# A change to a kernel

A Trainium2 kernel in raw Bass. Each change is traced through the code before it is run; then its result is given, and at the end why.

## The inputs

From the reference program:

~~~python
kernel_name = 'mk_adj_resnorm_d4_adj_r2_0249e4'
~~~

The reference program's inputs, by name, type and shape:

~~~text
x: float32 [8, 1024, 128]
adj: float32 [1024, 1024]
L0_gnn_weight: float32 [128, 128]
L0_gnn_bias: float32 [128]
L1_gnn_q: float32 [128, 128]
L1_gnn_k: float32 [128, 128]
L1_gnn_v: float32 [128, 128]
L2_gnn_g_w: float32 [257]
L2_gnn_g_b: float32 []
L2_gnn_weight: float32 [128, 128]
L2_gnn_bias: float32 [128]
L3_gnn_weight: float32 [3, 1, 128, 128]
L3_gnn_bias: float32 [1, 1, 128]
~~~

## The kernel

This version passes the check below. Parts that the changes do not touch are left out, as marked.

~~~python
import concourse.bass as bass
from concourse import mybir
from contextlib import ExitStack
import numpy as np
F32 = mybir.dt.float32
F16 = mybir.dt.float16
U32 = mybir.dt.uint32
ALU = mybir.AluOpType
ACT = mybir.ActivationFunctionType
AX = mybir.AxisListType
B, N, D = 8, 1024, 128
P = 128
C = N // P
HALF = 512
# ... lines 15 to 18 left out
X_UP = 16.0
# ... lines 20 to 31 left out
LN_ARG = (4, 4, 5, 4)
LN_LINKS = (5, 5, 6, 5)
# ... lines 34 to 57 left out
def adj_resnorm(nc, x, adj, adj_t, w_first, w2, w3, rows, out):
    ctx = ExitStack()
    with ctx:
# ... lines 61 to 67 left out
        a_hi = sb("a_hi", [P, C, N], F16)
        a_lo = sb("a_lo", [P, C, N], F16)
# ... lines 70 to 88 left out
        x0s = sb("x0s", [P, 2, C, D], F16)
# ... lines 90 to 99 left out
        xas = (sb("xa", [P, C, D]), sb("xb1", [P, C, D]))
        qT, kT, w0_sb, v_sb, m_sb = (xas[1][:, j] for j in range(5))
        x2s = sb("x2s", [P, 2, C, D], F16)
# ... lines 103 to 123 left out
        row_bufs.append(x2s[:].rearrange("p a c d -> p (a c d)").bitcast(F32))
        r0 = ps("r0", [P, N])
        r1 = ps("r1", [P, N])
        av = ps("av", [P, 3, HALF])
        m7 = ps("m7", [P, HALF])
        r2 = av[:].rearrange("p a n -> p (a n)")[:, 0:N]
# ... lines 130 to 133 left out
        names = ("w_in bc_in wq_in iu_ok x_in x1_in ident_ok const_ok m_cp w3_c m_mm w_max w_sum w_red w_ok wj_c "
# ... lines 135 to 137 left out
                 "s_mm th ex pm ph pl av_mm e1a e1a_c x2_hi sj_c e1b "
                 "sj_l xx_mm xb_c xb_ok y2_mm y2_hi y2_lo rr_mm p2_mm l2_c x3t_mm x3t_hi x3t_lo "
                 "r_mm r_hi r_lo p_mm p_cp u_mm u_ok t_mm q_ok q_hi q_lo o_mm fa f_c stored").split()
        names += [f"ln{k_}{end}" for k_ in range(4) for end in ("", "_r", "_v", "_a")]
        S = {n_: sem(n_) for n_ in names}
# ... lines 143 to 145 left out
        def half(h):
            return slice(h * HALF, (h + 1) * HALF)
        def chunk(c):
            return slice(c * P, (c + 1) * P)
        def half_chunks(h):
            return slice(h * C // 2, (h + 1) * C // 2)
        def is_first(i, n):
            return isinstance(i, int) and i == n
        def x0_of(b):
            return outb if b == 1 else x0
        def y2_src(b, h):
            if is_first(b, B - 1):
                return r1[:, half(h)]
            return r0[:, half(1)] if b in (0, B - 2) and h == 1 else m7[:]
# ... lines 160 to 162 left out
        def _(sp):
            for h in range(2):
                sp.dma_start(x0[:, half_chunks(h)], x[0][:, half_chunks(h)]).then_inc(S[("x_a", "x_b")[h]], 16)
# ... lines 166 to 189 left out
            for h, (first, end) in enumerate(END_PARTS):
                sp.wait_ge(S["ln3_v"], h + 1)
                sp.wait_ge(S["ln3_a"], B + h)
                sp.dma_start(out_v[B - 1][:, first:end], z_end.outb[:, first:end]).then_inc(S["stored"], 16)
            sp.wait_ge(S["stored"], 16 * (B + 1))
        @block.gpsimd
        def _(pool):
            nc.gpsimd.memset(ident[:], 0.0).then_inc(S["ident_ok"], 1)
            pool.wait_ge(S["ident_ok"], 1)
            nc.gpsimd.affine_select(out=ident[:], in_=ident[:], compare_op=ALU.not_equal, fill=1.0, base=0,
                                    pattern=[[-1, P]], channel_multiplier=1).then_inc(S["ident_ok"], 1)
            nc.gpsimd.memset(minus_half[:], -0.5).then_inc(S["ident_ok"], 1)
            pool.wait_ge(S["ident_ok"], 3)
            def inverse_root(dst, src):
                return nc.gpsimd.tensor_tensor(dst, src, minus_half[:, 0:src.shape[-1]], ALU.pow)
            def norm_root(k_, b):
                pool.wait_ge(S[f"ln{k_}"], LN_LINKS[k_] * b + LN_ARG[k_])
                inverse_root(small[:, k_, ROOT], small[:, k_, ARG]).then_inc(S[f"ln{k_}_r"], 1)
            def row_root(b):
                pool.wait_ge(S["e0_c"], row_links(b + 1))
                inverse_root(small[:, 4, ROOT], small[:, 4, ARG]).then_inc(S["norm_r"], 1)
            row_root(0)
            norm_root(0, 0)
            row_root(1)
            norm_root(0, 1)
            pool.wait_ge(S["deg_ok"], C)
            inverse_root(dis[:], deg[:]).then_inc(S["dis_ok"], 1)
            norm_root(1, 0)
            for i in range(1, B - 1):
                norm_root(2, i - 1)
                if i >= 2:
                    norm_root(3, i - 2)
                norm_root(1, i)
# ... lines 223 to 229 stand in the diff
            norm_root(3, B - 3)
            norm_root(3, B - 2)
            for h, part in enumerate(END_PARTS):
                hc = slice(*part)
                pool.wait_ge(S["ln3"], LN_LINKS[3] * (B - 1) + LN_ARG[3] * (h + 1))
                nc.gpsimd.tensor_tensor(small[:, END, ROOT, hc], small[:, END, ARG, hc], minus_half[:, hc],
                                        ALU.pow).then_inc(S["ln3_r"], 1)
        @block.scalar
        def _(act):
            def copy(dst, src, scale=1.0, **more):
                return nc.scalar.activation(dst, src, ACT.Copy, scale=scale, **more)
            def x0_hi(b):
                act.wait_ge(S["x_st"], 5 * (b + 1))
                copy(x0s[:, 0], x0_of(b)[:], xinv[:]).then_inc(S["x_hi"], 1)
            def first_x0_hi(h):
                act.wait_ge(S["x_st"], 5)
                copy(x0s[:, 0, half_chunks(h)], x0[:, half_chunks(h)], xinv[:]).then_inc(S["x_hi"], 1)
            for c in range(C):
                act.wait_ge(adj_in[c], 16)
                if c < C - 1:
                    copy(a_hi[:, c], adjT[:, c], ADJ_UP).then_inc(S["adj_hi"], 1)
                else:
                    for h in range(2):
                        copy(a_hi[:, c, half(h)], adjT[:, c, half(h)], ADJ_UP).then_inc(S["adj_hi"], 1)
                if c == 0:
                    first_x0_hi(0)
                    first_x0_hi(1)
                if c == 1:
                    act.wait_ge(S["m_mm"], 1)
                    copy(m_sb, m7[:, 2 * P:3 * P]).then_inc(S["m_cp"], 1)
            def scale_adj(first, last_):
                for c in range(first, last_):
                    act.wait_ge(S["adj_lo"], c + 1 if c < C - 1 else C + 1)
                    copy(adjT[:, c], adjT[:, c], LO_UP * P_UP).then_inc(S["adj_up"], 1)
            def degrees(first, last_):
                for c in range(first, last_):
                    act.wait_ge(row_in[c], 16)
                    copy(junk[:, c * N:(c + 1) * N] if c < C - 1 else last_junk, row_bufs[c % len(row_bufs)], accum_out=deg[:, c:c + 1]).then_inc(S["deg_ok"], 1)
            def bias_rows():
                act.wait_ge(S["bc_in"], 16)
                act.wait_ge(S["sc_ok"], 1)
                for c in range(C):
                    l_ = copy(b3_rows[:, c], b3_bc[:], root_deg[:, c:c + 1])
                l_.then_inc(S["b3_ok"], 1)
            def norm(k_, b, t, first, end=C):
                act.wait_ge(S[f"ln{k_}"], LN_LINKS[k_] * (b + 1))
                for j in range(first, end):
# ... lines 277 to 280 left out
            def copy_x2(b):
                act.wait_ge(S["ln1_v"], b + 1)
                act.wait_ge(S["ln1_a"], b + 1)
                if not is_first(b, 0):
                    act.wait_ge(S["y2_mm"], 2 * b)
                copy(x2s[:, 0], xas[b % 2][:], X_UP).then_inc(S["x2_hi"], 1)
            def y2_hi(b, h):
                act.wait_ge(S["y2_mm"], 2 * b + h + 1)
                copy(yT[:, 0, half(h)], y2_src(b, h), Y2_DOWN).then_inc(S["y2_hi"], 1)
            def x3t_hi(z, b, h):
                act.wait_ge(S["x3t_mm"], 2 * b + h + 1)
                copy(z.xq[:, 0, half(h)], z.acc[:, half(h)], X_UP).then_inc(S["x3t_hi"], 1)
            def r_hi(z, b, h):
                act.wait_ge(S["r_mm"], 2 * b + h + 1)
                for j in range(h * C // 2, (h + 1) * C // 2):
                    l_ = copy(z.gr[:, 0, chunk(j)], r2[:, chunk(j)], r_scale[:, j:j + 1])
                l_.then_inc(S["r_hi"], 1)
            def p_copy(z, b):
                act.wait_ge(S["p_mm"], b + 1)
                copy(z.pq[:], cd(z.acc[:]), R_DOWN * Q_DOWN).then_inc(S["p_cp"], 1)
            def q_hi(z, b, h):
# ... lines 302 to 304 left out
                for j in range(h * C // 2, (h + 1) * C // 2):
                    l_ = copy(z.xq[:, 0, chunk(j)], z.pq[:, j], q_scale[:, j:j + 1])
                l_.then_inc(S["q_hi"], 1)
            def y0_hi(b, h, src):
                act.wait_ge(S["y0_mm"], 2 * b + h + 1)
                copy(yT[:, 0, half(h)], src, Y0_DOWN).then_inc(S["y0_hi"], 1)
            def x1t_hi(b, src):
                for h in range(2):
                    act.wait_ge(S["x1t_mm"], 2 * b + h + 1)
                    copy(xts[b % 2][:, 0, half(h)], src[:, half(h)], X_UP).then_inc(S["x1t_hi"], 1)
            def g_hi(b, src):
                for h in range(2):
                    act.wait_ge(S["g_mm"], 2 * b + h + 1)
                    copy(gs[b % 2][:, 0, half(h)], src[:, half(h)], W_DOWN).then_inc(S["g_hi"], 1)
            def v_hi(b, src):
                for h in range(2):
                    act.wait_ge(S["v_mm"], 2 * b + h + 1)
                    copy(vhis[b % 2][:, half_chunks(h), 0:D], cd(src[:])[:, half_chunks(h)], W_DOWN).then_inc(S["v_hi"], 1)
            def v_scaled(b):
                act.wait_ge(S["v_hi"], 2 * (b + 1))
                copy(vhss[b % 2][:, :, 0:D], vhis[b % 2][:, :, 0:D], 1.0 / LO_UP).then_inc(S["v_s"], 1)
            def exponent(i, t):
# ... lines 327 to 331 left out
                nc.scalar.activation(att[:, s], dst[:], ACT.Tanh, scale=c_tanh).then_inc(S["th"], 1)
                act.wait_ge(S["th"], t8 + t + 1)
                nc.scalar.activation(att[:, s], att[:, s], ACT.Exp, scale=TANH_CAP).then_inc(S["ex"], 1)
            def p_hi_part(i, t):
# ... lines 336 to 339 left out
                copy(p_hi[:, s], att[:, s], 1.0 / LO_UP).then_inc(S["ph"], 1)
# ... lines 341 to 345 left out
            def start():
                scale_adj(0, 3)
                y0_hi(0, 0, r1[:, half(0)])
                y0_hi(0, 1, r1[:, half(1)])
                degrees(0, 3)
                x0_hi(1)
                for h in range(2):
                    act.wait_ge(S["dg_mm"], h + 1)
                    copy(d_hi[:, half(h)], r0[:, half(h)], 1.0 / ADJ_UP).then_inc(S["dg_hi"], 1)
# ... lines 355 to 362 left out
                y0_hi(1, 1, av[:, 2])
# ... lines 364 to 389 left out
                y2_hi(0, 0)
                x0_hi(2)
            def front(i):
                for t in range(C):
# ... lines 394 to 396 left out
                    if t == 5 and i < B - 1:
                        act.wait_ge(S["p0_mm"], 2 * (i + 1))
                        y2_hi(i - 1, 0)
                p_hi_part(i, C - 1)
            def back(i):
# ... lines 402 to 405 left out
                y2_hi(i - 1, 1)
# ... lines 407 to 409 left out
                y0_hi(i + 1, 0, r1[:, half(0)])
                norm(2, i - 1, x3, V_CHUNKS)
                if last:
                    norm(3, i - 2, outb, 0, C // 2)
                    act.wait_ge(S["o_mm"], 2 * (i - 1))
                for h in range(2):
                    x3t_hi(z_all, i - 1, h)
                y0_hi(i + 1, 1, r1[:, half(1)])
                r_hi(z_all, i - 1, 0)
                if last:
                    act.wait_ge(S["q_lo"], 2 * (i - 1))
                p_copy(z_all, i - 1)
                r_hi(z_all, i - 1, 1)
                for h in range(2):
                    row_squares(i + 1, h)
                norm(1, i, xas[i % 2], V_CHUNKS)
                q_hi(z_all, i - 1, 0)
                if last:
                    norm(3, i - 2, outb, C // 2)
                copy_x2(i)
                q_hi(z_all, i - 1, 1)
                norm(0, i + 1, xas[(i + 1) % 2], V_CHUNKS)
                x1t_hi(i + 1, r1)
                g_hi(i + 1, r2)
                v_hi(i + 1, r1)
                v_scaled(i + 1)
            start()
            back(1)
            for i in range(2, B - 1):
                front(i)
                back(i)
# ... lines 441 to 447 stand in the diff
                l_.then_inc(S["ln1_a"], 1)
# ... lines 449 to 459 stand in the diff
            act.wait_ge(S["p2_mm"], B - 1)
            for h in range(2):
                y2_hi(B - 1, h)
            act.wait_ge(S["o_mm"], 2 * (B - 2))
            for h in range(2):
                x3t_hi(z_all, B - 2, h)
            for h in range(2):
                r_hi(z_all, B - 2, h)
            act.wait_ge(S["q_lo"], 2 * (B - 2))
            p_copy(z_all, B - 2)
            norm(2, B - 1, z_end.x3, V_CHUNKS)
            for h in range(2):
                x3t_hi(z_end, B - 1, h)
            for h in range(2):
                r_hi(z_end, B - 1, h)
            p_copy(z_end, B - 1)
            q_hi(z_all, B - 2, 0)
            q_hi(z_all, B - 2, 1)
            norm(3, B - 3, outb, 0)
            for h in range(2):
                q_hi(z_end, B - 1, h)
            norm(3, B - 2, outb, 0)
            for h, (first, end) in enumerate(END_PARTS):
                act.wait_ge(S["ln3"], LN_LINKS[3] * (B - 1) + 2 * LN_ARG[3] + 1 + h)
                for j in range((first + end) // 2, end):
                    l_ = nc.scalar.activation(z_end.outb[:, j], z_end.outb[:, j], ACT.Identity,
                                              scale=small[:, END, ROOT, j:j + 1], bias=small[:, END, SHIFT, j:j + 1])
                l_.then_inc(S["ln3_a"], 1)
        @block.vector
        def _(dve):
            tt = nc.vector.tensor_tensor
            ts = nc.vector.tensor_scalar
            stt = nc.vector.scalar_tensor_tensor
# ... lines 493 to 500 left out
            def ln_arg(k_, b, cs=slice(0, C), at=None, before=0):
                ch = Count(dve, S[f"ln{k_}"], b, LN_ARG[k_])
                ch.base, ch.n = LN_LINKS[k_] * b + before, 1
                ch.wait()
                at = k_ if at is None else at
                st, sm = stats[:, at, cs], small[:, at, :, cs]
                me, mo = st[:, :, 0, 1], st[:, :, 1, 1]
                tt(sm[:, 0], me, mo, ALU.subtract)
                ch.mark(stt(sm[:, 2], st[:, :, 0, 2], 0.0 if k_ == 3 else D * EPS, st[:, :, 1, 2], ALU.add, ALU.add))
                stt(sm[:, 4], me, -1.0, mo, ALU.mult, ALU.subtract)
                ch.wait()
                if k_ == 3:
                    stt(sm[:, 1], sm[:, 0], 0.25, sm[:, 0], ALU.mult, ALU.mult)
                    ch.link(stt(sm[:, 3], sm[:, 2], 1.0 / D, eps_deg[:, cs], ALU.mult, ALU.add))
                    ch.mark(tt(sm[:, ARG], sm[:, 3], sm[:, 1], ALU.add))
                else:
                    ch.link(stt(sm[:, 1], sm[:, 0], 0.25, sm[:, 0], ALU.mult, ALU.mult))
                    if k_ == 2:
                        ch.link(stt(sm[:, 3], sm[:, 2], 1.0 / D, sm[:, 1], ALU.mult, ALU.add))
                        ch.mark(tt(sm[:, ARG], sm[:, 3], dis2[:, cs], ALU.mult))
                    else:
                        ch.mark(stt(sm[:, ARG], sm[:, 2], 1.0 / D, sm[:, 1], ALU.mult, ALU.add))
                ch.end()
            def shift(sm):
                return stt(sm[:, SHIFT], sm[:, 4], 0.5, sm[:, ROOT], ALU.mult, ALU.mult)
            def ln_begin(k_, b, src):
                ln_stats(k_, b, src)
                ln_arg(k_, b)
# ... lines 529 to 531 left out
            def ln_norm(k_, b, t):
                dve.wait_ge(S[f"ln{k_}"], LN_LINKS[k_] * (b + 1))
# ... lines 534 to 539 left out
            nc.vector.memset(x1T[:, 0, half(0)], 1.0)
            nc.vector.memset(vhis[0][:, :, D:D + 1], 1.0)
            nc.vector.memset(vhss[0][:, :, D:D + 1], 1.0 / LO_UP).then_inc(S["const_ok"], 1)
            def first_x0_max():
                for h in range(2):
                    dve.wait_ge(S[("x_a", "x_b")[h]], 16)
                    nc.vector.tensor_reduce(wmax[:, h:h + 1], x0[:, half_chunks(h)].rearrange("p c d -> p (c d)"), AX.X, ALU.max,
# ... lines 547 to 568 left out
            def first_x0_lo(h):
                hc = half_chunks(h)
                dve.wait_ge(S["x_hi"], h + 1)
                stt(x0s[:, 1, hc], x0[:, hc], xinv[:], x0s[:, 0, hc], ALU.mult, ALU.subtract).then_inc(S["x_lo"], 1)
            def x0_lo(b):
                dve.wait_ge(S["x_hi"], b + 2)
                stt(x0s[:, 1], x0_of(b)[:], xinv[:], x0s[:, 0], ALU.mult, ALU.subtract).then_inc(S["x_lo"], 1)
# ... lines 576 to 581 left out
            def weights_max(first, weights):
                for j, w in enumerate(weights, first):
# ... lines 584 to 589 left out
            def third_layer_weights():
# ... lines 591 to 594 left out
                ch.link(stt(w3c[:, 1], w3_sb[:, 2], 4.0, w3_sb[:, 1], ALU.mult, ALU.add))
# ... lines 596 to 599 left out
            def weights_scale(part, cs):
                n_ = cs.stop - cs.start
                dve.wait_ge(S["w_sum"], part + 1)
# ... lines 603 to 606 left out
            xw = X_UP * SUM_UP
            def first_coefs():
                ts(c_w0, wpow[:, 0:1], 1.0 / (ADJ_UP * Y0_DOWN * SUM_UP), None, ALU.mult)
                ts(c_tanh, wpow[:, 1:2], 1.0 / (X_UP * xw * W_DOWN * float(np.sqrt(float(D))) * TANH_CAP), None, ALU.mult)
# ... lines 611 to 614 left out
            def weights_split(*which):
# ... lines 616 to 618 left out
                for j in which:
                    w, hi, lo = parts[j]
                    w_ch.link(ts(hi, w, winv[:, j:j + 1], None, ALU.mult))
                    w_ch.mark(stt(lo, w, winv[:, j:j + 1], hi, ALU.mult, ALU.subtract))
            def gate_range():
# ... lines 624 to 627 left out
                ts(wjp[:, 3:4], wjp[:, 1:2], 1.0 / (X_UP * SJ_UP), None, ALU.mult)
# ... lines 629 to 634 left out
            def l2_coef():
                w_ch.link(ts(c_l2, wpow[:, 3:4], 1.0 / (X_UP * SUM_UP * ADJ_UP * Y2_DOWN), None, ALU.mult))
                w_ch.mark(ts(c_l2, c_l2, wr_gb[:, 0:1], None, ALU.mult))
            for c in range(C):
                parts = [slice(0, N)] if c < C - 1 else [half(0), half(1)]
                for n_, part in enumerate(parts):
                    dve.wait_ge(S["adj_hi"], c + 1 + n_)
                    stt(a_lo[:, c, part], adjT[:, c, part], ADJ_UP, a_hi[:, c, part], ALU.mult,
                        ALU.subtract).then_inc(S["adj_lo"], 1)
# ... lines 644 to 648 left out
            def row_scales():
                dve.wait_ge(S["dis_ok"], 1)
                tt(dis2[:], dis[:], dis[:], ALU.mult)
                stt(r_scale[:], dis[:], -R_DOWN, dis[:], ALU.mult, ALU.mult)
                stt(q_scale[:], dis[:], -1.0, dis[:], ALU.mult, ALU.mult)
# ... lines 654 to 657 left out
            def split_lo(dst, src, scale, hi, name, count):
                dve.wait_ge(S[name + "_hi"], count)
                stt(dst, src, scale, hi, ALU.mult, ALU.subtract).then_inc(S[name + "_lo"], 1)
            def y2_lo(b, h):
                split_lo(yT[:, 1, half(h)], y2_src(b, h), Y2_DOWN, yT[:, 0, half(h)], "y2", 2 * b + h + 1)
# ... lines 663 to 665 left out
            def sums(b):
# ... lines 667 to 669 left out
                ts(xb[:, 0], xs[:, 0:1].to_broadcast([P, P]), 1.0 / X_UP, None, ALU.mult)
# ... lines 671 to 677 left out
            def l2_rank_one(ch, z, b):
                ch.wait()
                for j in range(C):
                    l_ = stt(z.x3[:, j], tmp[:, 0], sig[:, j:j + 1], xas[b % 2][:, j], ALU.mult, ALU.add)
# ... lines 682 to 685 left out
            def l2_end(ch, z, b):
                dve.wait_ge(S["p2_mm"], b + 1)
                ch.link(stt(z.x3[:], cd(z.acc[:]), c_l2, z.x3[:], ALU.mult, ALU.add))
                ch.end()
            def x3t_lo(z, b, h):
                split_lo(z.xq[:, 1, half(h)], z.acc[:, half(h)], X_UP, z.xq[:, 0, half(h)], "x3t", 2 * b + h + 1)
            def r_lo(z, b, h):
                dve.wait_ge(S["r_hi"], 2 * b + h + 1)
                for j in range(h * C // 2, (h + 1) * C // 2):
                    l_ = stt(z.gr[:, 1, chunk(j)], r2[:, chunk(j)], r_scale[:, j:j + 1], z.gr[:, 0, chunk(j)],
                             ALU.mult, ALU.subtract)
                l_.then_inc(S["r_lo"], 1)
            def u_part(z, b):
                dve.wait_ge(S["u_mm"], b + 1)
                if is_first(b, 0):
                    dve.wait_ge(S["b3_ok"], 1)
                stt(z.u[:], cd(r2), c_u, b3_rows[:], ALU.mult, ALU.add).then_inc(S["u_ok"], 1)
            def q_part(z, b, h):
                hc = half_chunks(h)
                dve.wait_ge(S["t_mm"], 2 * b + h + 1)
                dve.wait_ge(S["p_cp"], b + 1)
                stt(z.pq[:, hc], cd(z.acc[:])[:, hc], 2.0 * Q_DOWN / ADJ_UP, z.pq[:, hc],
                    ALU.mult, ALU.add).then_inc(S["q_ok"], 1)
            def q_lo(z, b, h):
                dve.wait_ge(S["q_hi"], 2 * b + h + 1)
                for j in range(h * C // 2, (h + 1) * C // 2):
                    l_ = stt(z.xq[:, 1, chunk(j)], z.pq[:, j], q_scale[:, j:j + 1], z.xq[:, 0, chunk(j)],
                             ALU.mult, ALU.subtract)
                l_.then_inc(S["q_lo"], 1)
            def end_sum(b, h):
                hc = half_chunks(h)
                dve.wait_ge(S["o_mm"], 2 * b + h + 1)
                stt(u[:, hc], cd(r0[:])[:, hc], c_o, u[:, hc], ALU.mult, ALU.add).then_inc(S["fa"], 1)
            def row_sums(b):
                ch = Count(dve, S["e1a_c"], b, 2)
                dve.wait_ge(S["av_mm"], C * (b + 1))
                for k_ in range(3):
                    w = min(3, C - 3 * k_)
                    l_ = nc.vector.reciprocal(rsum[:, 3 * k_:3 * k_ + w], av[:, k_, D:D + AVW * (w - 1) + 1:AVW])
# ... lines 725 to 727 left out
            def attention_residual(b, j):
                o = (j % 3) * AVW
                xa = xas[b % 2]
                return stt(xa[:, j], av[:, j // 3, o:o + D], rinv[:, j:j + 1], xa[:, j], ALU.mult, ALU.add)
            def sj_low():
                return tt(one_sj[:, :, 2], sj[:], one_sj[:, :, 1], ALU.subtract)
            def sj_step(ch, b, step, low=True):
                if step == 0:
                    dve.wait_ge(S["ln1_a"], b + 1 + is_first(b, B - 1))
                    dve.wait_ge(S["ln1_v"], b + 1 + is_first(b, B - 1))
# ... lines 738 to 741 left out
                if step == 2:
                    ch.link(tt(tmp[:], xas[b % 2][:], row(wi_bc[:]), ALU.mult))
                    if low:
                        sj_low()
# ... lines 746 to 749 left out
            def x2_lo(b):
                dve.wait_ge(S["x2_hi"], b + 1)
                stt(x2s[:, 1], xas[b % 2][:], X_UP, x2s[:, 0], ALU.mult, ALU.subtract).then_inc(S["e1b"], 1)
# ... lines 753 to 756 left out
            def p_lo_part(i, t):
                t8, s = i * C, t % RING
                dve.wait_ge(S["ph"], t8 + t + 1)
                stt(p_lo[:, s], p_hi[:, s], -LO_UP, att[:, s], ALU.mult, ALU.add).then_inc(S["pl"], 1)
            def y0_lo(b, h, src):
                split_lo(yT[:, 1, half(h)], src, Y0_DOWN, yT[:, 0, half(h)], "y0", 2 * b + h + 1)
            def x1t_lo(b, src):
                for h in range(2):
                    split_lo(xts[b % 2][:, 1, half(h)], src[:, half(h)], X_UP, xts[b % 2][:, 0, half(h)], "x1t", 2 * b + h + 1)
            def g_lo(b, src):
                for h in range(2):
                    split_lo(gs[b % 2][:, 1, half(h)], src[:, half(h)], W_DOWN, gs[b % 2][:, 0, half(h)], "g", 2 * b + h + 1)
            def v_lo(b, src):
                for h in range(2):
                    hc = half_chunks(h)
                    split_lo(vlos[b % 2][:, hc], cd(src[:])[:, hc], W_DOWN, vhis[b % 2][:, hc, 0:D], "v", 2 * b + h + 1)
            class Rows:
                def __init__(self, b):
                    self.b, self.xa = b, xas[b % 2]
# ... lines 776 to 780 left out
                def y_half(self, h, src):
                    hc = half_chunks(h)
                    dve.wait_ge(S["p0_mm"], 2 * self.b + h + 1)
                    l_ = stt(self.xa[:, hc], cd(src)[:, hc], self.scale, row(b0_bc[:], C // 2), ALU.mult, ALU.add)
# ... lines 785 to 788 left out
                def stats_half(self, h):
                    l_ = chunk_stats(4, self.xa, range(h * C // 2, (h + 1) * C // 2))
                    if h == 1:
                        self.ch.link(l_)
                def arg(self):
                    ch = self.ch
                    if self.b < 2:
                        ch.link(tt(pair[:], stats[:, 4, :, :, 1], stats[:, 4, :, :, 1], ALU.mult))
                        ch.link(stt(pair[:], pair[:], D / 2.0, stats[:, 4, :, :, 2], ALU.mult, ALU.add))
# ... lines 798 to 802 left out
                def residual(self):
                    dve.wait_ge(S["norm_r"], self.b + 1)
                    for j in range(C):
                        l_ = stt(self.xa[:, j], self.xa[:, j], small[:, 4, ROOT, j:j + 1], x0_of(self.b)[:, j], ALU.mult, ALU.add)
                    l_.then_inc(S["e0"], 1)
                    dve.wait_ge(S["e0"], self.b + 1)
            def loop_lo(h):
                split_lo(d_lo[:, half(h)], r0[:, half(h)], 1.0 / ADJ_UP, d_hi[:, half(h)], "dg", h + 1)
            def start():
# ... lines 812 to 817 left out
                y0_lo(0, 0, r1[:, half(0)])
                y0_lo(0, 1, r1[:, half(1)])
# ... lines 820 to 841 left out
                y0_lo(1, 1, av[:, 2])
# ... lines 843 to 903 left out
                sj_low().then_inc(S["sj_l"], 1)
# ... lines 905 to 918 left out
            def relu_residual(i):
# ... lines 920 to 922 left out
                stt(outb[:], u[:], 0.0, x3[:], ALU.max, ALU.add).then_inc(S["f_c"], 1)
# ... lines 924 to 948 left out
            def back(i, l2_ch):
                last = i >= 2
                xa, xn = xas[i % 2], xas[(i + 1) % 2]
# ... lines 952 to 959 left out
                if last:
                    ln_arg(3, i - 2)
# ... lines 962 to 966 left out
                y0_lo(i + 1, 0, r1[:, half(0)])
# ... lines 968 to 978 left out
                ln_stats(1, i, xa)
                y0_lo(i + 1, 1, r1[:, half(1)])
                r_lo(z_all, i - 1, 0)
                rows.y_half(1, r1[:])
                ln_arg(1, i)
                r_lo(z_all, i - 1, 1)
                u_part(z_all, i - 1)
                rows.arg()
                ln_shift(1, i)
                ln_norm(1, i, xa)
                q_part(z_all, i - 1, 0)
                rows.residual()
                q_lo(z_all, i - 1, 0)
                ln_begin(0, i + 1, xn)
                q_part(z_all, i - 1, 1)
                x2_lo(i)
                ln_shift(0, i + 1)
                ln_norm(0, i + 1, xn)
                q_lo(z_all, i - 1, 1)
                for k_ in range(2):
                    sj_step(sj_ch, i, k_)
                x1t_lo(i + 1, r1)
                sj_step(sj_ch, i, 2)
                end_sum(i - 1, 0)
                g_lo(i + 1, r2)
                v_lo(i + 1, r1)
                if i + 2 < B:
                    x0_max(i + 2)
                end_sum(i - 1, 1)
                sj_step(sj_ch, i, 3)
            back(1, start())
            for i in range(2, B - 1):
                back(i, front(i))
            front(B - 1)
            xa = xas[(B - 1) % 2]
# ... lines 1014 to 1056 stand in the diff
            sums(B - 1)
            for h in range(2):
                x3t_lo(z_all, B - 2, h)
            sj_step(sj_ch, B - 1, 2, False)
            sj_step(sj_ch, B - 1, 3)
            for h in range(2):
                r_lo(z_all, B - 2, h)
            l2_ch = Count(dve, S["l2_c"], B - 1, L2_LINKS)
            l2_read(l2_ch, B - 1, av[:, 2])
            dve.wait_ge(S["pl"], C * B)
            l2_rank_one(l2_ch, z_end, B - 1)
            l2_row(l2_ch, z_end)
            l2_end(l2_ch, z_end, B - 1)
            ln_begin(2, B - 1, z_end.x3)
            u_part(z_all, B - 2)
            q_part(z_all, B - 2, 0)
            ln_shift(2, B - 1)
            ln_norm(2, B - 1, z_end.x3)
            for h in range(2):
                x3t_lo(z_end, B - 1, h)
            for h in range(2):
                r_lo(z_end, B - 1, h)
            q_part(z_all, B - 2, 1)
            for h in range(2):
                q_lo(z_all, B - 2, h)
            u_part(z_end, B - 1)
            ln_arg(3, B - 3)
            ln_shift(3, B - 3)
            for h in range(2):
# ... lines 1086 to 1092 left out
            stt(outb[:], u[:], 0.0, x3[:], ALU.max, ALU.add).then_inc(S["f_c"], 1)
# ... lines 1094 to 1097 left out
            def end_part(h, first, end):
                hc = slice(first, end)
                dve.wait_ge(S["o_mm"], 2 * B - 1 + h)
                stt(z.u[:, hc], cd((r1[:], r2)[h])[:, hc], c_o, z.u[:, hc], ALU.mult, ALU.add).then_inc(S["fa"], 1)
                dve.wait_ge(S["fa"], 2 * B - 1 + h)
                stt(z.outb[:, hc], z.u[:, hc], 0.0, z.x3[:, hc], ALU.max, ALU.add).then_inc(S["f_c"], 1)
                dve.wait_ge(S["f_c"], B + h)
                chunk_stats(END, z.outb, range(first, end)).then_inc(S["ln3"], 1)
                ln_arg(3, B - 1, hc, END, LN_ARG[3] * h)
            def end_norm(h, first, end):
                dve.wait_ge(S["ln3_r"], B + h)
                sm = small[:, END, :, first:end]
                links = LN_LINKS[3] * (B - 1) + 2 * LN_ARG[3] + 1 + h
                shift(sm).then_inc(S["ln3"], 1)
                dve.wait_ge(S["ln3"], links)
                for j in range(first, (first + end) // 2):
# ... lines 1114 to 1116 left out
            for h, part in enumerate(END_PARTS):
                end_part(h, *part)
            for h, part in enumerate(END_PARTS):
                end_norm(h, *part)
        @block.tensor
        def _(pe):
            mm = nc.tensor.matmul
            def keep_busy(n):
                for _ in range(n):
                    mm(r2[:, half(0)], ident_up[:], x1T[:, 0, half(0)], start=True, stop=True)
# ... lines 1127 to 1137 left out
            def split_product(dst, s_hi, s_lo, m_hi, m_lo, start, stop):
                mm(dst, s_hi, m_hi, start=start, stop=False, skip_group_check=True)
                mm(dst, s_hi, m_lo, start=False, stop=False, skip_group_check=True)
                return mm(dst, s_lo, m_hi, start=False, stop=stop, skip_group_check=True)
# ... lines 1142 to 1145 left out
            def project_half(dst, srcT, w_hi, w_lo, h):
                for j in range(h * C // 2, (h + 1) * C // 2):
                    l_ = split_product(dst[:, chunk(j)], srcT[:, 0, chunk(j)], srcT[:, 1, chunk(j)], w_hi, w_lo, True, True)
# ... lines 1149 to 1152 left out
            def apply_laplacian(dst, src, first, last_):
                for j in range(first, last_):
                    for m in range(C):
                        l_ = split_product(dst[:, chunk(j)], a_hi[:, m, chunk(j)], a_lo[:, m, chunk(j)],
                                           src[:, 0, chunk(m)], src[:, 1, chunk(m)], m == 0, m == C - 1)
                return l_
            def laplacian_part(dst, src, h, first, end):
                for j in range(h * C // 2, (h + 1) * C // 2):
                    for m in range(first, end):
                        l_ = split_product(dst[:, chunk(j)], a_hi[:, m, chunk(j)], a_lo[:, m, chunk(j)],
                                           src[:, 0, chunk(m)], src[:, 1, chunk(m)], m == 0 and j == h * C // 2, m == C - 1)
                return l_
            def adj_x0(h, first=0, last_=C, dst=r1, at=None, loops=True):
                own = [m for m in range(C) if m // (C // 2) == h]
                order = own + [m for m in range(C) if m not in own]
                base = h * HALF
                for n_ in range(first, last_):
                    m = order[n_]
                    if m in own and loops:
                        ends = (base, m * P, (m + 1) * P, base + HALF)
                        pieces = [(a, e) for a, e in zip(ends, ends[1:]) if a < e]
                        for x_part, hi, lo in ((0, a_hi, d_hi), (0, a_lo, d_lo), (1, a_hi, d_hi)):
                            for a, e in pieces:
                                src = lo[:, a:e] if a == m * P else hi[:, m, a:e]
                                l_ = mm(dst[:, a:e], x0s[:, x_part, m], src, start=(n_ == 0 and x_part == 0 and hi is a_hi and a == base),
                                        stop=False, skip_group_check=True)
                        continue
                    l_ = split_product(dst[:, half(h if at is None else at)], x0s[:, 0, m], x0s[:, 1, m], a_hi[:, m, half(h)],
                                       a_lo[:, m, half(h)], n_ == 0, n_ == C - 1)
                    if m in own:
                        for part in range(2):
                            mm(dst[:, chunk(m if at is None else m % (C // 2))], x0s[:, part, m], ident_up[:], start=False, stop=False,
                               skip_group_check=True)
                if last_ == C:
                    l_.then_inc(S["y0_mm"], 1)
            def loop_blocks():
                for h in range(2):
                    for m in range(h * C // 2, (h + 1) * C // 2):
                        dst = r0[:, chunk(m)]
                        mm(dst, ident_up[:], a_hi[:, m, chunk(m)], start=True, stop=False, skip_group_check=True)
                        mm(dst, ident_up[:], a_lo[:, m, chunk(m)], start=False, stop=False, skip_group_check=True)
# ... lines 1194 to 1209 stand in the diff
                            skip_group_check=True)
                l_.then_inc(S["xx_mm"], 1)
            def sums_w2(dst, b):
                pe.wait_ge(S["xb_ok"], b + 1)
                mm(dst[:, 0:P], xb[:, 0], w2_sb[:], start=True, stop=True)
                mm(dst[:, P:2 * P], xb[:, 1], w2_sb[:], start=True, stop=True).then_inc(S["rr_mm"], 1)
            def weights_sum(part, first, end):
                pe.wait_ge(S["w_max"], end)
                mm(m7[:, 3 * P:3 * P + end - first], ones[:], wmax[:, first:end], start=True, stop=True).then_inc(S["w_sum"], 1)
            for c in range(C):
                if c == 3:
                    weights_sum(0, 0, 3)
                if c in (0, C // 2):
                    pe.wait_ge(S["x_lo"], 1 + 2 * c // C)
                for h in range(2):
                    if h == 0 or c == C - 1:
                        pe.wait_ge(S["adj_lo"], c + h + 1)
                    l_ = split_product(r1[:, half(h)], x0s[:, 0, c], x0s[:, 1, c], a_hi[:, c, half(h)], a_lo[:, c, half(h)],
                                       c == 0, c == C - 1)
                    if c // (C // 2) == h:
                        for part in range(2):
                            l_ = mm(r1[:, chunk(c)], x0s[:, part, c], ident_up[:], start=False, stop=False, skip_group_check=True)
                    if c == C - 1:
                        l_.then_inc(S["y0_mm"], 1)
            def layer0_half(b, h, dst):
                pe.wait_ge(S["y0_lo"], 2 * b + h + 1)
                project_half(dst, yT, w0s[:, 0], w0s[:, 1], h).then_inc(S["p0_mm"], 1)
            def row_max_sum(b):
                pe.wait_ge(S["x_max"], b + 1)
# ... lines 1239 to 1244 left out
            def g_product(b, dst):
                xt = xts[b % 2]
                for h in range(2):
                    pe.wait_ge(S["x1t_lo"], 2 * b + h + 1)
                    split_product(dst[:, half(h)], ms[:, 0], ms[:, 1], xt[:, 0, half(h)], xt[:, 1, half(h)],
# ... lines 1250 to 1253 left out
            def scores(i, t):
                xt, g = xts[i % 2], gs[i % 2]
                dst = (r1, r0)[(t + (i == 0)) % 2]
                for h in range(2):
                    l_ = split_product(dst[:, half(h)], xt[:, 0, chunk(t)], xt[:, 1, chunk(t)],
                                       g[:, 0, half(h)], g[:, 1, half(h)], True, True)
                l_.then_inc(S["s_mm"], 1)
            def next_scores(i, t):
                pe.wait_ge(S["th"], i * C + t - 1)
                scores(i, t)
            def attend(i, t):
# ... lines 1265 to 1267 left out
                for j in range(C):
                    o = (j % 3) * AVW
                    acc = av[:, j // 3, o:o + D + 1]
# ... lines 1271 to 1276 left out
            def start():
# ... lines 1278 to 1285 left out
                adj_x0(1, 0, 4, av[:, 2], 0, False)
                x1_t(0, r1)
                adj_x0(1, 4, 6, av[:, 2], 0, False)
                pe.wait_ge(S["w_red"], 10)
                g_product(0, r2)
                adj_x0(1, 6, C, av[:, 2], 0, False)
# ... lines 1292 to 1308 left out
                pe.wait_ge(S["th"], C - 1)
                x1_t(1, r0)
                attend(0, 5)
                pe.wait_ge(S["th"], C)
# ... lines 1313 to 1331 left out
                pe.wait_ge(S["e1b"], 1)
                adj_x2_part(0, 0)
                attend(1, 3)
                next_scores(1, 7)
                adj_x2_part(0, 1)
                attend(1, 4)
                adj_x2_part(0, 2)
                attend(1, 5)
                adj_x2_part(0, 3)
                pe.wait_ge(S["th"], 2 * C)
                pe.wait_ge(S["sj_l"], 1)
                sum_x2(r0)
                adj_x2_part(0, 4, r0)
                adj_x2_part(0, 5, r0)
                attend(1, 6)
                sums_w2(r0, 0)
                adj_x2_part(0, 6, r0)
                attend(1, 7)
                adj_x2_part(0, 7, r0)
            def front(i):
                nxt = i < B - 1
                def adj_x2(part):
                    if part == 0:
                        pe.wait_ge(S["l2_c"], L2_LINKS * (i - 1) + 1)
                    adj_x2_part(i - 1, part)
# ... lines 1357 to 1363 left out
                pe.wait_ge(S["e1b"], i)
                pe.wait_ge(S["y2_lo"], 2 * (i - 1))
                sum_x2(m7)
# ... lines 1367 to 1386 left out
                if nxt:
                    adj_x2(4)
                    attend(i, 5)
                    for part in range(5, 8):
                        adj_x2(part)
                    attend(i, 6)
                    attend(i, 7)
                else:
# ... lines 1395 to 1398 left out
                    pe.wait_ge(S["th"], (i + 1) * C)
                    for part in range(4, 8):
                        adj_x2_part(i - 1, part, r0)
            def back(i):
                ahead = 2 * is_first(i, 1)
# ... lines 1404 to 1407 left out
                pe.wait_ge(S["th"], (i + 1) * C)
# ... lines 1409 to 1438 left out
                laplacian_part(r0, xq, 0, C // 2, C).then_inc(S["o_mm"], 1)
                pe.wait_ge(S["u_ok"], i)
                g_product(i + 1, r2)
                v_product(i + 1, r1)
                laplacian_part(r0, xq, 1, C // 2, C).then_inc(S["o_mm"], 1)
            def last_chunk(dst, src, first, end):
                for m in range(first, end):
                    l_ = split_product(dst[:, chunk(C - 1)], a_hi[:, m, chunk(C - 1)], a_lo[:, m, chunk(C - 1)],
                                       src[:, 0, chunk(m)], src[:, 1, chunk(m)], m == 0, m == C - 1)
                return l_
            def x3_t(z, b):
                pe.wait_ge(S["ln2_v"], b + 1)
                transpose_half(z.acc, z.x3, 0).then_inc(S["x3t_mm"], 1)
                pe.wait_ge(S["ln2_a"], b + 1)
                transpose_half(z.acc, z.x3, 1).then_inc(S["x3t_mm"], 1)
            def r_product(z, b):
                for h in range(2):
                    pe.wait_ge(S["x3t_lo"], 2 * b + h + 1)
                    project_half(r2, z.xq, w3s[:, 0, 0], w3s[:, 0, 1], h).then_inc(S["r_mm"], 1)
            def p_product(z):
                project(z.acc, z.xq, w3s[:, 1, 0], w3s[:, 1, 1]).then_inc(S["p_mm"], 1)
            def u_product(z, b):
                pe.wait_ge(S["r_lo"], 2 * b + 1)
                project_half(r2, z.xq, w3s[:, 2, 0], w3s[:, 2, 1], 0)
                pe.wait_ge(S["r_lo"], 2 * b + 2)
                project_half(r2, z.xq, w3s[:, 2, 0], w3s[:, 2, 1], 1).then_inc(S["u_mm"], 1)
            start()
            back(1)
            for i in range(2, B - 1):
# ... lines 1468 to 1482 stand in the diff
            sums_w2(av[:, 2], B - 1)
            pe.wait_ge(S["e1a"], B + 1)
            r_product(z_all, B - 2)
            p_product(z_all)
            u_product(z_all, B - 2)
            pe.wait_ge(S["p_cp"], B - 1)
            apply_laplacian(r0, rs, 0, C // 2).then_inc(S["t_mm"], 1)
            apply_laplacian(r0, rs, C // 2, C - 1)
            x3_t(z_end, B - 1)
            last_chunk(r0, rs, 0, C // 2)
            pe.wait_ge(S["u_ok"], B - 1)
            r_product(z_end, B - 1)
            p_product(z_end)
            last_chunk(r0, rs, C // 2, C).then_inc(S["t_mm"], 1)
            u_product(z_end, B - 1)
            pe.wait_ge(S["p_cp"], B)
            for h in range(2):
                apply_laplacian(r1, z_end.gr, h * C // 2, (h + 1) * C // 2).then_inc(S["t_mm"], 1)
            pe.wait_ge(S["q_lo"], 2 * (B - 1))
            for h in range(2):
                apply_laplacian(r0, xq, h * C // 2, (h + 1) * C // 2).then_inc(S["o_mm"], 1)
            pe.wait_ge(S["q_lo"], 2 * B)
            for h, (first, end) in enumerate(END_PARTS):
                if h == 1:
                    pe.wait_ge(S["u_ok"], B)
                apply_laplacian((r1, r2)[h], z_end.xq, first, end).then_inc(S["o_mm"], 1)
def kernel(**inputs):
    import numpy as _np
# ... lines 1511 to 1535 left out
~~~

## The check

Each version is built for the chip and then run in the instruction-level simulator with its race detector on. The run must end, and the outputs must be finite and agree with the reference within bounds. A version can fail by a data race, a semaphore race, a deadlock, NaN or inf, wrong values, a read of memory that it has not written, or a refusal by the build. The simulator fills memory that was never written with NaN and refuses most reads of bytes that still belong to an earlier tile.

## Change 1, to the kernel above

~~~diff
--- before.py
+++ after.py
@@ -223,7 +223,7 @@
                 row_root(i + 1)
                 norm_root(0, i + 1)
             for h in range(2):
-                pool.wait_ge(S["ln1"], LN_LINKS[1] * (B - 1) + LN_ARG[1] * (h + 1))
+                pool.wait_ge(S["ln1"], LN_LINKS[1] * (B - 1 + h) + LN_ARG[1])
                 inverse_root(small[:, 1, ROOT, half_chunks(h)], small[:, 1, ARG, half_chunks(h)]).then_inc(S["ln1_r"], 1)
             norm_root(2, B - 2)
             norm_root(2, B - 1)
@@ -441,7 +441,7 @@
             front(B - 1)
             xa = xas[(B - 1) % 2]
             def last_norm(h):
-                act.wait_ge(S["ln1"], LN_LINKS[1] * (B - 1) + 2 * LN_ARG[1] + 1 + h)
+                act.wait_ge(S["ln1"], LN_LINKS[1] * (B + h))
                 for j in range(h * C // 2 + C // 4, (h + 1) * C // 2):
                     l_ = nc.scalar.activation(xa[:, j], xa[:, j], ACT.Identity, scale=small[:, 1, ROOT, j:j + 1],
                                               bias=small[:, 1, SHIFT, j:j + 1])
@@ -449,11 +449,11 @@
             def last_x2(h):
                 act.wait_ge(S["ln1_v"], B + h)
                 act.wait_ge(S["ln1_a"], B + h)
-                copy(x2s[:, 0, half_chunks(h)], xa[:, half_chunks(h)], X_UP).then_inc(S["x2_hi"], 1)
+                copy(x0s[:, 0, half_chunks(h)], xa[:, half_chunks(h)], X_UP).then_inc(S["x2_hi"], 1)
             y2_hi(B - 2, 0)
-            y2_hi(B - 2, 1)
             last_norm(0)
             last_x2(0)
+            y2_hi(B - 2, 1)
             last_norm(1)
             last_x2(1)
             norm(2, B - 2, x3, V_CHUNKS)
@@ -1014,43 +1014,48 @@
             dve.wait_ge(S["f_c"], B - 2)
             ln_stats(3, B - 3, outb)
             row_sums(B - 1)
-            def last_arg(h):
+            def last_residual(h):
                 for j in range(h * C // 2, (h + 1) * C // 2):
                     l_ = attention_residual(B - 1, j)
                 l_.then_inc(S["e1a"], 1)
+            def last_stats(h):
                 dve.wait_ge(S["e1a"], B + h)
                 chunk_stats(1, xa, range(h * C // 2, (h + 1) * C // 2)).then_inc(S["ln1"], 1)
-                ln_arg(1, B - 1, half_chunks(h), None, LN_ARG[1] * h)
             def last_norm(h):
                 dve.wait_ge(S["ln1_r"], B + h)
                 shift(small[:, 1, :, half_chunks(h)]).then_inc(S["ln1"], 1)
-                dve.wait_ge(S["ln1"], LN_LINKS[1] * (B - 1) + 2 * LN_ARG[1] + 1 + h)
+                dve.wait_ge(S["ln1"], LN_LINKS[1] * (B + h))
                 for j in range(h * C // 2, h * C // 2 + C // 4):
                     l_ = ts(xa[:, j], xa[:, j], small[:, 1, ROOT, j:j + 1], small[:, 1, SHIFT, j:j + 1], ALU.mult, ALU.add)
                 l_.then_inc(S["ln1_v"], 1)
             def last_x2_lo(h):
                 hc = half_chunks(h)
                 dve.wait_ge(S["x2_hi"], B + h)
-                stt(x2s[:, 1, hc], xa[:, hc], X_UP, x2s[:, 0, hc], ALU.mult, ALU.subtract).then_inc(S["e1b"], 1)
-            last_arg(0)
-            last_arg(1)
+                stt(x0s[:, 1, hc], xa[:, hc], X_UP, x0s[:, 0, hc], ALU.mult, ALU.subtract).then_inc(S["e1b"], 1)
+            last_residual(0)
+            last_stats(0)
+            ln_arg(1, B - 1, half_chunks(0))
+            last_residual(1)
+            last_norm(0)
+            last_stats(1)
+            last_x2_lo(0)
+            ln_arg(1, B - 1, half_chunks(1), None, LN_LINKS[1])
             y2_lo(B - 2, 0)
-            last_norm(0)
             y2_lo(B - 2, 1)
             last_norm(1)
-            last_x2_lo(0)
-            last_x2_lo(1)
             l2_ch = Count(dve, S["l2_c"], B - 2, L2_LINKS)
             l2_ch.n = 2
             l2_row(l2_ch, z_all)
+            last_x2_lo(1)
             l2_end(l2_ch, z_all, B - 2)
             ln_begin(2, B - 2, x3)
             sj_ch = Count(dve, S["sj_c"], B - 1, 5)
             for k_ in range(2):
                 sj_step(sj_ch, B - 1, k_)
             ln_shift(2, B - 2)
+            dve.wait_ge(S["ln2"], LN_LINKS[2] * (B - 1))
+            sj_low().then_inc(S["sj_l"], 1)
             ln_norm(2, B - 2, x3)
-            sj_low().then_inc(S["sj_l"], 1)
             y2_lo(B - 1, 0)
             y2_lo(B - 1, 1)
             sums_read(B - 1, av[:, 2])
@@ -1194,16 +1199,17 @@
                         l_ = mm(dst, ident_up[:], ident_up[:], start=False, stop=True, skip_group_check=True)
                     l_.then_inc(S["dg_mm"], 1)
             def adj_x2_part(b, part, dst=None):
+                xs2 = x0s if is_first(b, B - 1) else x2s
                 h, m0 = part // 4, 2 * (part % 4)
                 if part == 4 and dst is None:
                     pe.wait_ge(S["y2_lo"], 2 * b + 1)
                 dst = m7[:] if dst is None else dst[:, half(h)]
                 for m in range(m0, m0 + 2):
-                    l_ = split_product(dst, x2s[:, 0, m], x2s[:, 1, m], a_hi[:, m, half(h)], a_lo[:, m, half(h)],
+                    l_ = split_product(dst, xs2[:, 0, m], xs2[:, 1, m], a_hi[:, m, half(h)], a_lo[:, m, half(h)],
                                        m == 0, m == C - 1)
                 if part % 4 == 3:
                     l_.then_inc(S["y2_mm"], 1)
-            def sum_x2(dst):
+            def sum_x2(dst, x2s=x2s):
                 for j in range(C):
                     mm(dst[:, 0:3], x2s[:, 0, j], one_sj[:, j], start=(j == 0), stop=False, skip_group_check=True)
                     l_ = mm(dst[:, 0:2], x2s[:, 1, j], one_sj[:, j, 0:2], start=False, stop=(j == C - 1),
@@ -1468,15 +1474,19 @@
                 front(i)
                 back(i)
             front(B - 1)
+            pe.wait_ge(S["th"], C * B)
+            pe.wait_ge(S["e1b"], B)
+            adj_x2_part(B - 1, 0, r1)
+            adj_x2_part(B - 1, 1, r1)
             pe.wait_ge(S["y2_lo"], 2 * (B - 1))
-            pe.wait_ge(S["th"], C * B)
             project(r0, yT, w2s[:, 0], w2s[:, 1]).then_inc(S["p2_mm"], 1)
-            for first in (0, 2):
-                pe.wait_ge(S["e1b"], B + first // 2)
-                for part in (first, first + 1, first + 4, first + 5):
-                    adj_x2_part(B - 1, part, r1)
+            adj_x2_part(B - 1, 4, r1)
+            adj_x2_part(B - 1, 5, r1)
+            pe.wait_ge(S["e1b"], B + 1)
+            for part in (2, 3, 6, 7):
+                adj_x2_part(B - 1, part, r1)
             pe.wait_ge(S["sj_l"], 2)
-            sum_x2(av[:, 2])
+            sum_x2(av[:, 2], x0s)
             x3_t(z_all, B - 2)
             pe.wait_ge(S["y2_lo"], 2 * B)
             project(r1, yT, w2s[:, 0], w2s[:, 1]).then_inc(S["p2_mm"], 1)
~~~

### Trace

**Step 1. The hunks in order.**
- Pool: the two last layer-1 root waits become `LN_LINKS[1] * (B - 1 + h) + LN_ARG[1]`, on semaphore `ln1`.
- Activation: `last_norm` waits `ln1` at `LN_LINKS[1] * (B + h)`. `last_x2` writes `x0s[:, 0]` instead of `x2s[:, 0]`. `y2_hi(B - 2, 1)` moves behind `last_x2(0)`.
- Vector: `last_arg` is split, and residual, stats, argument, norm and low split are interleaved by half. `last_x2_lo` writes `x0s[:, 1]`. `last_x2_lo(1)` sits between `l2_row` and `l2_end`. `sj_low` moves before `ln_norm(2, ...)`, behind a new wait on `ln2`.
- Tensor helpers: `adj_x2_part` picks `x0s` for b = 7, and `sum_x2` takes its source as a parameter.
- Tensor tail: parts 0, 1 into `r1` go before the `r0` projection, and parts 4, 5 after it. Then come the second `e1b` wait, parts 2, 3, 6, 7, and `sum_x2(av[:, 2], x0s)`.

**Step 2. Do the `ln1` counts still agree?** B = 8, links 5, argument 4. Batches 0 to 6 leave 35. `last_stats(0)` gives 36. In `ln_arg`, base is 35 and n is 1, so it waits for 36; its mark, link and mark give 37, 38, 39. Pool h = 0 waits 5·7+4 = 39. `shift` gives 40, and both `last_norm(0)` waits are 5·8 = 40. `last_stats(1)` gives 41. `ln_arg` with `before` = 5 has base 40 and waits 41, then reaches 42, 43, 44. Pool h = 1 waits 5·8+4 = 44. The second shift gives 45, matching 5·9. The number of steps inside each Count is unchanged, so `ch.end()` sees the same n.

**Step 3. Can another increment meet one of those waits?** All `ln1` increments come from Vector. Vector waits for 40 before it issues the increment to 41, and for 41 before the argument chain goes on. Shift(1) is held by `ln1_r` at 9, which Pool raises only after 44. Each value therefore has one possible producer.

**Step 4. Interleaved halves of `xa`, `stats`, `small`.** `last_residual(1)` writes chunks 4 to 7. `last_norm(0)` touches chunks 0, 1 on Vector and 2, 3 on Activation. Before `last_stats(1)` reads chunks 4 to 7, the wait `e1a` ≥ 9 stands; seven earlier batches plus two halves make 9. `ln_arg` for half 1 writes `small` columns 4 to 7 while Activation reads columns 2 and 3. Shift(0) now comes before `y2_lo(6, 0)`: could Activation still be reading the SHIFT of batch 6? `sj_step(…, 6, 0)` in `back(6)` waited `ln1_a` ≥ 7, so those reads are over.

**Step 5. May `x0s` be overwritten here?** Both tensors have shape [P, 2, C, D] in F16, so the indexing is legal. The last input user of `x0s` is layer 0 of batch 7. Its product raises `y0_mm` to 16 on its last matmul. Activation's `back(6)` runs `y0_hi(7, 1, ...)`, which waits `y0_mm` ≥ 16. The Trainium skill, on the tensor engine, states that matmuls complete in program order, so every earlier read of `x0s` is finished. For `x0_lo(7)` reading `x0s[:, 0]`, the printed first-batch path waits `x_lo` before the product; the wait for batch 7 is in left-out lines, but the product must consume that low part. No `x0_hi(8)` is printed.

**Step 6. Who fills `x0s` before it is read?** `last_x2(0)` waits `ln1_v` ≥ 8 and `ln1_a` ≥ 8 and fills chunks 0 to 3, giving `x2_hi` 8. `last_x2_lo(0)` waits 8, writes the low part, and `e1b` goes from 7 to 8. Tensor waits `e1b` ≥ 8, then parts 0, 1 read chunks 0 to 3; parts 4, 5 read the same chunks. After `e1b` ≥ 9, parts 2, 3, 6, 7 read chunks 4 to 7. `sum_x2` reads all eight from `x0s`. No b = 7 reader is left on `x2s`, and `front(7)` passes b = 6, so it stays on `x2s`. Whether storage of `z_end` overlaps `x0s` is in left-out lines. The printed `z_end.x3` write comes after `sums(B - 1)` and after the `pl` wait, late in the tail.

**Step 7. PSUM.** Parts 0, 1 write `r1` half 0 after `th` ≥ 64, when the last score reader has finished. Meanwhile `y2_hi(6, 1)` and `y2_lo(6, 1)` read `r0` half 1, and `y2_lo(6, 0)` reads `m7`: other banks. The `r0` projection still follows `y2_lo` ≥ 14. Part 4 has start for m = 0 in the bank of `r1` half 1 only, so it cannot clear the bits of parts 0, 1. Each half accumulates m = 0 to 7 in order, and `y2_mm` becomes 15, then 16. The projection in between uses `r0`.

**Step 8. Does the earlier `e1b` wait close a cycle?** Tensor stops at `e1b` ≥ 8 after `front(7)`, whose parts 4 to 7 already took `y2_mm` to 14. Activation needs `y2_mm` 13, then `ln1` 40, then `ln1_v` 8. Vector reaches `last_x2_lo(0)` needing `av_mm`, Pool's root and `x2_hi` 8. None needs the projection. `y2_hi(6, 1)` needs 14, which is present. `y2_lo(6, 0)` and `y2_lo(6, 1)` follow, then Pool's second root. `last_x2_lo(1)` waits `x2_hi` 9, and Activation gets there from `ln1` 45 and `ln1_v` 9 with no need of `l2_end`. `l2_end` then waits `p2_mm` ≥ 7, which needs only `e1b` 8 and `y2_lo` 14, both already given.

**Step 9. `last_x2_lo(1)` between `l2_row` and `l2_end`.** It writes only `x0s` and raises only `e1b`, so it adds nothing to the `l2_c` chain. How `l2_row` ends is left out, but that adjacency is not weakened by one more instruction.

**Step 10. Is the moved `sj_low` safe?** It reads `sj` and `one_sj[:, :, 1]` from the sj steps. The Trainium skill warns that Vector's drain does not make a same-engine read after write safe. The new wait is `ln2` ≥ 6·7 = 42. Batch 6 starts at 36; stats and argument reach 41, and the shift issued after both sj steps gives 42. That is the same value `ln_norm` waits for, and it came before `sj_low` in the old order too. Against the previous `sum_x2(m7)` reading `one_sj`, `l2_end` has waited `p2_mm` ≥ 7, whose projection follows that sum on Tensor. `sj_l` reaches 2 before the last `sum_x2`.

**Step 11. Reuse of `yT` and `av[:, 2]`.** `y2_hi(7, h)` still stands behind `p2_mm` ≥ 7. The sum into `av[:, 2]` follows `e1b` 9, hence after both residual halves read `av`.

**Step 12. Weighing.** No count, bank or buffer conflict was found. The riskiest new access is the write of `x0s[:, 0]` in `last_x2(0)`, no longer behind `y2_mm` 14; the line that closes it is `act.wait_ge(S["y0_mm"], 2 * b + h + 1)` with b = 7, h = 1. The remaining doubt is unseen aliasing of `x0s`. The forecast is that the version passes.

Verdict before the run: it passes the check (chance of passing: 88 in 100).

### Result

The version passed the check. It also gave the right result on a Trainium2 chip.

## Why change 1 passed

A near version failed with a data race:

~~~text
RaceCondition: Single-core race (core 0)
WRITE(x2s) without proper synchronization with prior op READ(x2s) which is PE instruction #6483, but this WRITE is only synchronized with PE instructions through #6481.
Prior Instruction I-10691 :  PE Matmult out=[dt.float32@r0_set+512:[[1024, 128], [1, 512]]] in=[dt.float16@a_lo_set+512:[[8192, 128], [1, 512]], dt.float16@x2s_set:[[2048, 128], [1, 128]]] start_tensor_calc=False stop_tensor_calc=False tile_size=(128, 128) tile_position=(0, 0) 
[cut]
~~~

From that version to this one:

~~~diff
--- before.py
+++ after.py
@@ -450,5 +450,5 @@
                 act.wait_ge(S["ln1_v"], B + h)
                 act.wait_ge(S["ln1_a"], B + h)
-                copy(x2s[:, 0, half_chunks(h)], xa[:, half_chunks(h)], X_UP).then_inc(S["x2_hi"], 1)
+                copy(x0s[:, 0, half_chunks(h)], xa[:, half_chunks(h)], X_UP).then_inc(S["x2_hi"], 1)
             y2_hi(B - 2, 0)
             last_norm(0)
@@ -1032,5 +1032,5 @@
                 hc = half_chunks(h)
                 dve.wait_ge(S["x2_hi"], B + h)
-                stt(x2s[:, 1, hc], xa[:, hc], X_UP, x2s[:, 0, hc], ALU.mult, ALU.subtract).then_inc(S["e1b"], 1)
+                stt(x0s[:, 1, hc], xa[:, hc], X_UP, x0s[:, 0, hc], ALU.mult, ALU.subtract).then_inc(S["e1b"], 1)
             last_residual(0)
             last_stats(0)
@@ -1053,6 +1053,7 @@
             for k_ in range(2):
                 sj_step(sj_ch, B - 1, k_)
+            ln_shift(2, B - 2)
+            dve.wait_ge(S["ln2"], LN_LINKS[2] * (B - 1))
             sj_low().then_inc(S["sj_l"], 1)
-            ln_shift(2, B - 2)
             ln_norm(2, B - 2, x3)
             y2_lo(B - 1, 0)
@@ -1199,4 +1200,5 @@
                     l_.then_inc(S["dg_mm"], 1)
             def adj_x2_part(b, part, dst=None):
+                xs2 = x0s if is_first(b, B - 1) else x2s
                 h, m0 = part // 4, 2 * (part % 4)
                 if part == 4 and dst is None:
@@ -1204,9 +1206,9 @@
                 dst = m7[:] if dst is None else dst[:, half(h)]
                 for m in range(m0, m0 + 2):
-                    l_ = split_product(dst, x2s[:, 0, m], x2s[:, 1, m], a_hi[:, m, half(h)], a_lo[:, m, half(h)],
+                    l_ = split_product(dst, xs2[:, 0, m], xs2[:, 1, m], a_hi[:, m, half(h)], a_lo[:, m, half(h)],
                                        m == 0, m == C - 1)
                 if part % 4 == 3:
                     l_.then_inc(S["y2_mm"], 1)
-            def sum_x2(dst):
+            def sum_x2(dst, x2s=x2s):
                 for j in range(C):
                     mm(dst[:, 0:3], x2s[:, 0, j], one_sj[:, j], start=(j == 0), stop=False, skip_group_check=True)
@@ -1485,5 +1487,5 @@
                 adj_x2_part(B - 1, part, r1)
             pe.wait_ge(S["sj_l"], 2)
-            sum_x2(av[:, 2])
+            sum_x2(av[:, 2], x0s)
             x3_t(z_all, B - 2)
             pe.wait_ge(S["y2_lo"], 2 * B)
~~~

The fragile spot is `last_x2(0)`. The change moves `y2_hi(B - 2, 1)` behind it, so the `y2_mm` ≥ 14 wait no longer precedes the copy. Before it, Activation has only `y2_hi(B - 2, 0)`, which waits `y2_mm` ≥ 13. `front(7)` still runs `adj_x2_part(i - 1, part, r0)` for parts 4 to 7, reading `x2s`.

The near version wrote `x2s[:, 0, half_chunks(h)]` there. Its message names a matmul into `r0_set+512` reading `a_lo_set+512` and `x2s_set`: the shape of the hi-by-`a_lo` product at m = 0 of part 4. The message names the written buffer but not the writing line. The read covers `x2s[:, 0, 0]`, and in the near version's tail only the copy of `last_x2(0)` writes those bytes; `last_x2_lo` writes `x2s[:, 1]`.

This version writes `x0s` instead, and `xs2 = x0s if is_first(b, B - 1) else x2s` together with `sum_x2(av[:, 2], x0s)` send the b = 7 readers there, while b = 6 stays on `x2s`. The last layer-0 product reading `x0s` is finished, because `y0_hi(i + 1, 1, ...)` in `back(6)` waits `y0_mm` ≥ 16 on the same Activation queue, and the Trainium skill says matmuls complete in program order.

The deciding rule, that a write must be ordered after earlier reads of the same bytes, comes from the message; the waits come from the code. The chip result was also right.

The trace in hindsight. The forecast was right. Steps 5 and 6 decided it: `y0_mm` ≥ 16 frees `x0s`, and every b = 7 reader moves to it while b = 6 keeps `x2s`. Step 12 named the dropped `y2_mm` 14 wait, which is what the near version tripped over. 

Step 5 leaned on the left-out `x_lo` wait for batch 7, step 6 on unseen `z_end` storage, and step 9 on the unseen end of `l2_row`. The pass shows that the checker found no conflict in any of the three; the right chip result agrees but does not prove the ordering.

To carry over. When a wait moves behind a write into a shared operand buffer, find the remaining matmul reads of that buffer; if the write is redirected, check that every matching reader follows it and that the new buffer's last reader is waited for earlier on the writing queue.
